# Raw-Bass pre-norm graph layer: layernorm to DRAM scratch, per-row sparse extraction of the adjacency, gather and diagonal matmuls, with a dense fallback loop

A Trainium2 kernel in raw Bass, reviewed for correctness before it was run.

## The reference

~~~python
import numpy as np
import jax
import jax.numpy as jnp
def _softmax(x, axis=-1):
    return jax.nn.softmax(x, axis=axis)
def _gelu(x):
    return jax.nn.gelu(x, approximate=True)
def _silu(x):
    return jax.nn.silu(x)
def _sigmoid(x):
    return jax.nn.sigmoid(x)
def _layernorm(x, axis=-1, eps=1e-5):
    m = jnp.mean(x, axis=axis, keepdims=True)
    v = jnp.var(x, axis=axis, keepdims=True)
    return (x - m) / jnp.sqrt(v + eps)
def _scatter_add(tgt, idx, src, axis=0):
    return tgt.at[idx].add(src)
def _segment_sum(src, seg, n):
    return jax.ops.segment_sum(src, seg, n)
kernel_name = 'mk_adj_preln_d1_adj_512_4799a3'
def setup_inputs(seed: int = 0):
    np.random.seed(seed)
    _w = jnp.asarray
    def _rec_inputs():
        import jax
        import jax.numpy as jnp
        _gk = jax.random.key(seed)
        x = -0.0002928 + 1 * jax.random.normal(jax.random.fold_in(_gk, 1), (8192, 512), jnp.float32)
        _a = jax.random.bernoulli(jax.random.fold_in(_gk, 2), 0.000488281, (8192, 8192))
        _a = jnp.logical_or(_a, jnp.swapaxes(_a, -1, -2))
        _a = jnp.logical_or(_a, jnp.eye(8192, dtype=bool))
        _af = _a.astype(jnp.float32)
        _af = _af * jax.random.uniform(jax.random.fold_in(_gk, 3), (8192, 8192), jnp.float32, 0.05, 5.41998)
        adj = _af
        return x, adj
    x, adj = _rec_inputs()
    def _L0_gnn_setup():
        import jax, jax.numpy as jnp
        import numpy as np
        N = 8192
        D = 512
        EPS = 1e-12
        key = jax.random.key(seed)
        k1, k2 = jax.random.split(key)
        cur = jax.random.normal(k1, (N, D), dtype=jnp.float32)
        incidence_m = jax.random.normal(k2, (N, N), dtype=jnp.float32)
        return {'cur': cur, 'incidence_m': incidence_m}
    _L0_gnn_all = _L0_gnn_setup()
    _L0_gnn_in = {k: v for k, v in _L0_gnn_all.items() if k in ()}
    del _L0_gnn_all
    return {
        "x": x,
        "adj": adj,
    }
def reference(x, adj):
    import jax
    import jax.numpy as jnp
    def _L0_gnn_ref(cur, incidence_m):
        import jax, jax.numpy as jnp
        import numpy as np
        N = 8192
        D = 512
        EPS = 1e-12
        mask = incidence_m > 0
        head = jax.lax.stop_gradient(mask.astype(incidence_m.dtype))
        head = head / jnp.maximum(jnp.sqrt(jnp.sum(head * head, axis=-1, keepdims=True)), EPS)
        inc = incidence_m + head
        edge_fea = inc @ cur
        edge_degree = jnp.sum(inc, axis=-1, keepdims=True)
        return edge_fea / edge_degree
    h = jnp.maximum(_layernorm(x, axis=-1), 0.0)
    x = x + _L0_gnn_ref(h, adj)
    return x
_drawn_inputs = setup_inputs
def setup_inputs(seed=0):
    import zlib
    import numpy as np
    out = dict(_drawn_inputs(seed))
    spreads = {}
    factors = {}
    for name, (base, spread) in spreads.items():
        noise = np.random.default_rng([zlib.crc32(name.encode()), seed]).standard_normal(out[name].shape)
        drawn = base * np.exp(spread * noise) if base else spread * noise
        out[name] = jnp.asarray(drawn.astype(out[name].dtype))
    for name, factor in factors.items():
        out[name] = (out[name] * factor).astype(out[name].dtype)
    return out
~~~

## The kernel

A first version; none has passed the check yet.

The kernel writes relu(layernorm(x)) to a DRAM scratch. For each 128-row tile it takes the top eight values of eight column segments, packs column and value halves into sortable keys, and recovers up to 24 columns and values per row. It gathers those rows of h and sums them in PSUM with matmuls against diagonal matrices of the weights, then divides by the degree and adds the residual. Tiles with a full segment, more than 24 entries or a negative value are listed and recomputed densely at the end.

~~~python
import concourse.bass as bass
from concourse import mybir
from contextlib import ExitStack
P = 128
def add_graph_layer(nc, x, adj, out):
    fp32 = mybir.dt.float32
    bf16 = mybir.dt.bfloat16
    u32 = mybir.dt.uint32
    ALU = mybir.AluOpType
    ACT = mybir.ActivationFunctionType
    AX = mybir.AxisListType
    N, D = x.shape
    TILES = N // P
    EPS_NORM = 1e-5
    EPS_HEAD = 1e-12
    SEGS = 8
    SEG = N // SEGS
    CAND = 8 * SEGS
    QUARTERS = 4
    QCOLS = N // QUARTERS
    SEGS_Q = SEGS // QUARTERS
    SLOTS = 24
    BIAS = 128
    TOP = BIAS + N - 1
    FIXED = 16
    EXTRA = [(16, 18), (18, 20), (20, 24)]
    DIAG_GROUPS = [(0, 8), (8, 16), (16, 24)]
    ROWS = 4
    LN = N // (P * ROWS)
    KB = N // P
    HCH = 8
    NCH = KB // HCH
    x_ln = x.rearrange("(c p j) d -> c p j d", p=P, j=ROWS)
    x_t = x.rearrange("(t p) d -> t p d", p=P)
    out_t = out.rearrange("(t p) d -> t p d", p=P)
    adj_t = adj.rearrange("(t p) n -> t p n", p=P)
    ctx = ExitStack()
    with ctx:
        def sb(name, shape, dt):
            return ctx.enter_context(nc.sbuf_tensor(name, shape, dt))
        def sem(name):
            return ctx.enter_context(nc.semaphore(name))
        h = nc.dram_tensor("h_scratch", [N, D], fp32, kind="Internal").ap()
        h_ln = h.rearrange("(c p j) d -> c p j d", p=P, j=ROWS)
        h_blk = h.rearrange("(c k p) d -> c p k d", p=P, k=HCH)
        A = sb("adj_tile", [P, 2, N], fp32)
        G = sb("gathered", [P, 2, SLOTS, D], fp32)
        diag = sb("diag", [P, 2, SLOTS, P], fp32)
        ident = sb("ident", [P, P], fp32)
        ones = sb("ones", [P, 1], fp32)
        junk = sb("junk", [P, QCOLS], bf16)
        xres = sb("x_residual", [P, 2, D], fp32)
        osb = sb("out_tile", [P, 2, D], fp32)
        cv = sb("cand_value", [P, CAND], fp32)
        ci = sb("cand_index", [P, CAND], u32)
        cpos = sb("cand_positive", [P, CAND], fp32)
        segtab = sb("segment_key", [P, SEGS], fp32)
        key0 = sb("key0", [P, CAND], u32)
        key = sb("key", [P, CAND], u32)
        khi = sb("key_high", [P, CAND], u32)
        klo = sb("key_low", [P, CAND], u32)
        shi = sb("sorted_high", [P, SLOTS], u32)
        slo = sb("sorted_low", [P, SLOTS], u32)
        su = sb("slot_rank", [P, SLOTS], u32)
        sl16 = sb("slot_low16", [P, SLOTS], u32)
        idx = sb("slot_column", [P, 2, SLOTS], u32)
        val = sb("slot_value", [P, 2, SLOTS], u32)
        pos = sb("slot_positive", [P, SLOTS], fp32)
        inc = sb("slot_inc", [P, 2, SLOTS], fp32)
        cnt = sb("count", [P, 2], fp32)
        full = sb("full_segments", [P, 1], fp32)
        fullf = sb("full_flags", [P, SEGS], fp32)
        neg = sb("negatives", [P, 2, QUARTERS], fp32)
        negf = sb("negative_flags", [P, QUARTERS], fp32)
        negs = sb("negative_count", [P, 1], fp32)
        over = sb("overfull", [P, 1], fp32)
        limits = sb("limits", [P, len(EXTRA)], fp32)
        flags = sb("flags", [P, len(EXTRA) + 1], fp32)
        need = sb("need", [1, 2, len(EXTRA) + 1], u32)
        root = sb("root", [P, 2], fp32)
        rootc = sb("root_clamped", [P, 1], fp32)
        head = sb("head", [P, 1], fp32)
        deg = sb("degree", [P, 1], fp32)
        rdeg = sb("inv_degree", [P, 2], fp32)
        tnum = sb("tile_number", [1, TILES], fp32)
        bad = sb("bad", [1, TILES], fp32)
        badk = sb("bad_key", [1, TILES], fp32)
        badl = sb("bad_list", [1, TILES], fp32)
        badu = sb("bad_list_int", [1, TILES], u32)
        badn = sb("bad_number", [1, 1], fp32)
        badnu = sb("bad_number_int", [1, 1], u32)
        xin = A[:, 0, :].rearrange("p (b j d) -> p b j d", b=4, j=ROWS)
        hst = A[:, 1, :].rearrange("p (b j d) -> p b j d", b=4, j=ROWS)
        st = sb("ln_stats", [P, 2, ROWS, 6], fp32)
        mv = sb("ln_mean_var", [P, 2, ROWS, 2], fp32)
        ve = sb("ln_var_eps", [P, 2, ROWS], fp32)
        sd = sb("ln_std", [P, 2, ROWS], fp32)
        rs = sb("ln_rstd", [P, 2, ROWS], fp32)
        nb = sb("ln_bias", [P, 2, ROWS], fp32)
        incT = sb("inc_T", [P, 2, P], fp32)
        dcnt = sb("dense_count", [P, 1], fp32)
        drt = sb("dense_root", [P, 1], fp32)
        drc = sb("dense_root_clamped", [P, 1], fp32)
        dhd = sb("dense_head", [P, 1], fp32)
        ddeg = sb("dense_degree", [P, 1], fp32)
        drd = sb("dense_inv_degree", [P, 1], fp32)
        acc = [ctx.enter_context(nc.psum_tensor(f"acc{b}", [P, D], fp32)) for b in range(2)]
        pflag = ctx.enter_context(nc.psum_tensor("pflag", [P, 512], fp32))
        ptr = [ctx.enter_context(nc.psum_tensor(f"ptr{b}", [P, 512], fp32)) for b in range(2)]
        pdense = ctx.enter_context(nc.psum_tensor("pdense", [P, D], fp32))
        const_step = sem("const_step")
        consts_set = sem("consts_set")
        zeroed = sem("zeroed")
        ln_loaded = [sem(f"ln_loaded{b}") for b in range(4)]
        ln_stat = sem("ln_stat")
        ln_var = sem("ln_var")
        ln_root = sem("ln_root")
        ln_scaled = sem("ln_scaled")
        ln_done = sem("ln_done")
        h_stored = [sem(f"h_stored{b}") for b in range(4)]
        adj_loaded = [[sem(f"adj_loaded{b}{q}") for q in range(QUARTERS)] for b in range(2)]
        x_loaded = [sem(f"x_loaded{b}") for b in range(2)]
        negs_checked = sem("negs_checked")
        vals_found = sem("vals_found")
        idx_found = sem("idx_found")
        pack = sem("pack")
        cols_ready = sem("cols_ready")
        count_ready = sem("count_ready")
        flags_ready = sem("flags_ready")
        flags_summed = sem("flags_summed")
        need_ready = sem("need_ready")
        root_ready = sem("root_ready")
        weigh = sem("weigh")
        inc_ready = sem("inc_ready")
        diag_ready = sem("diag_ready")
        gathered = [[sem(f"gathered{b}{g}") for g in range(2 + len(EXTRA))] for b in range(2)]
        acc_ready = sem("acc_ready")
        out_ready = sem("out_ready")
        out_stored = [sem(f"out_stored{b}") for b in range(2)]
        list_step = sem("list_step")
        list_ready = sem("list_ready")
        d_adj = sem("d_adj")
        d_x = sem("d_x")
        d_h = [sem(f"d_h{b}") for b in range(2)]
        d_step = sem("d_step")
        d_count = sem("d_count")
        d_root = sem("d_root")
        d_inc = sem("d_inc")
        d_tr = sem("d_tr")
        d_copied = sem("d_copied")
        d_mm = sem("d_mm")
        d_out = sem("d_out")
        d_stored = sem("d_stored")
        def hold(eng, signal, value):
            eng.wait_ge(consts_set, 1)
            eng.wait_ge(signal, value)
        block = ctx.enter_context(nc.Block())
        LAST = TILES // 2 - 1
        @block.sync
        def _(sp):
            def ln_load(i, b):
                sp.dma_start(xin[:, b], x_ln[i * 4 + b]).then_inc(ln_loaded[b], 16)
            def ln_store(i, b):
                sp.wait_ge(ln_done, i * 4 + b + 1)
                sp.dma_start(h_ln[i * 4 + b], hst[:, b]).then_inc(h_stored[b], 16)
            for b in range(4):
                ln_load(0, b)
            with sp.Fori(1, LN // 4) as i:
                for b in range(4):
                    ln_store(i - 1, b)
                    ln_load(i, b)
            for b in range(4):
                ln_store(LN // 4 - 1, b)
            def load_tile(i, b, first=False):
                for q in range(QUARTERS):
                    if not first:
                        sp.wait_ge(idx_found, i * (2 * SEGS) + (b - 2) * SEGS + (q + 1) * SEGS_Q)
                        sp.wait_ge(negs_checked, i * (2 * QUARTERS) + (b - 2) * QUARTERS + q + 1)
                    sp.dma_start(A[:, b, q * QCOLS:(q + 1) * QCOLS],
                                 adj_t[i * 2 + b, :, q * QCOLS:(q + 1) * QCOLS]).then_inc(adj_loaded[b][q], 16)
                if not first:
                    sp.wait_ge(out_ready, i * 2 + b - 1)
                sp.dma_start(xres[:, b], x_t[i * 2 + b]).then_inc(x_loaded[b], 16)
            def store_tile(i, b):
                sp.wait_ge(out_ready, i * 2 + b + 1)
                sp.dma_start(out_t[i * 2 + b], osb[:, b]).then_inc(out_stored[b], 16)
            for b in range(4):
                sp.wait_ge(h_stored[b], 16 * (LN // 4))
            for b in range(2):
                load_tile(0, b, first=True)
            with sp.Fori(1, TILES // 2) as i:
                for b in range(2):
                    load_tile(i, b)
                    store_tile(i - 1, b)
            for b in range(2):
                store_tile(LAST, b)
            for b in range(2):
                sp.wait_ge(out_stored[b], 16 * (TILES // 2))
            sp.wait_ge(list_ready, 1)
            n = sp.value_load(badnu[0:1, 0:1], min_val=0, max_val=TILES)
            with sp.If(n > 0):
                with sp.Fori(0, n) as j:
                    t = sp.value_load(badu[0:1, bass.ds(j, 1)], min_val=0, max_val=TILES - 1)
                    hold(sp, d_mm, j * KB)
                    hold(sp, d_stored, j * 16)
                    sp.dma_start(A[:, 0, :], adj_t[t]).then_inc(d_adj, 16)
                    sp.dma_start(xres[:, 0], x_t[t]).then_inc(d_x, 16)
                    for c in range(NCH):
                        if c >= 2:
                            sp.wait_ge(d_mm, j * KB + (c - 1) * HCH)
                        sp.dma_start(G[:, c % 2, 0:HCH, :], h_blk[c]).then_inc(d_h[c % 2], 16)
                    sp.wait_ge(d_out, j + 1)
                    sp.dma_start(out_t[t], osb[:, 0]).then_inc(d_stored, 16)
                hold(sp, d_stored, n * 16)
        @block.gpsimd
        def _(pool):
            steps = [0]
            def step(ins):
                steps[0] += 1
                ins.then_inc(const_step, 1)
                pool.wait_ge(const_step, steps[0])
            step(nc.gpsimd.memset(ident[:], 0.0))
            step(nc.gpsimd.affine_select(out=ident[:], in_=ident[:], compare_op=ALU.not_equal, fill=1.0,
                                         base=0, pattern=[[-1, P]], channel_multiplier=1))
            step(nc.gpsimd.memset(ones[:], 1.0))
            step(nc.gpsimd.iota(tnum[:], pattern=[[1, TILES]], base=1, channel_multiplier=0,
                                allow_small_or_imprecise_dtypes=True))
            for s in range(SEGS):
                step(nc.gpsimd.memset(segtab[:, s:s + 1], float((TOP - SEG * s) * 65536)))
            for k, (lo, _) in enumerate(EXTRA):
                step(nc.gpsimd.memset(limits[:, k:k + 1], float(lo)))
            pool.sem_inc(consts_set, 1)
            nc.gpsimd.memset(G[:, 0], 0.0).then_inc(zeroed, 1)
            nc.gpsimd.memset(G[:, 1], 0.0).then_inc(zeroed, 1)
            pool.wait_ge(zeroed, 2)
            for b in range(4):
                pool.wait_ge(h_stored[b], 16 * (LN // 4))
            def gather(b, s, done):
                nc.gpsimd.indirect_dma_start(
                    out=G[:, b, s, :], out_offset=None, in_=h[:, :],
                    in_offset=bass.IndirectOffsetOnAxis(ap=idx[:, b, s:s + 1], axis=0),
                    bounds_check=N - 1, oob_is_err=False).then_inc(done, 16)
            def gather_tile(i, b, first=False):
                if not first:
                    pool.wait_ge(acc_ready, i * 2 + b - 1)
                hold(pool, cols_ready, i * 2 + b + 1)
                for s in range(FIXED):
                    gather(b, s, gathered[b][s // 8])
                hold(pool, need_ready, i * 2 + b + 1)
                for k, (lo, hi) in enumerate(EXTRA):
                    v = pool.value_load(need[0:1, b, k:k + 1], min_val=0, max_val=P)
                    with pool.If(v > 0):
                        for s in range(lo, hi):
                            gather(b, s, gathered[b][2 + k])
                    with pool.Else():
                        pool.sem_inc(gathered[b][2 + k], 16 * (hi - lo))
            for b in range(2):
                gather_tile(0, b, first=True)
            with pool.Fori(1, TILES // 2) as i:
                for b in range(2):
                    gather_tile(i, b)
        @block.scalar
        def _(act):
            def ln_sqrt(i, b):
                act.wait_ge(ln_var, i * 4 + b + 1)
                nc.scalar.activation(sd[:, b % 2], ve[:, b % 2], ACT.Sqrt).then_inc(ln_root, 1)
            def ln_apply(i, b, first=False):
                act.wait_ge(ln_scaled, i * 4 + b + 1)
                if not first:
                    act.wait_ge(h_stored[b], i * 16)
                for j in range(ROWS):
                    last = nc.scalar.activation(hst[:, b, j], xin[:, b, j], ACT.Relu,
                                                bias=nb[:, b % 2, j:j + 1], scale=rs[:, b % 2, j:j + 1])
                last.then_inc(ln_done, 1)
            for b in range(4):
                ln_sqrt(0, b)
                ln_apply(0, b, first=True)
            with act.Fori(1, LN // 4) as i:
                for b in range(4):
                    ln_sqrt(i, b)
                    ln_apply(i, b)
            act.wait_ge(consts_set, 1)
            def check_tile(i, b):
                for q in range(QUARTERS):
                    act.wait_ge(adj_loaded[b][q], i * 16 + 16)
                    nc.scalar.activation(junk[:], A[:, b, q * QCOLS:(q + 1) * QCOLS], ACT.Relu, scale=-1.0,
                                         accum_out=neg[:, b, q:q + 1]).then_inc(negs_checked, 1)
            def diag_tile(i, b, first=False):
                act.wait_ge(inc_ready, i * 2 + b + 1)
                if not first:
                    act.wait_ge(acc_ready, i * 2 + b - 1)
                for lo, hi in DIAG_GROUPS:
                    for s in range(lo, hi):
                        last = nc.scalar.activation(diag[:, b, s], ident[:], ACT.Copy, scale=inc[:, b, s:s + 1])
                    last.then_inc(diag_ready, 1)
            def root_tile(i, b):
                act.wait_ge(count_ready, i * 2 + b + 1)
                nc.scalar.activation(root[:, b:b + 1], cnt[:, b:b + 1], ACT.Sqrt).then_inc(root_ready, 1)
            check_tile(0, 0)
            root_tile(0, 0)
            check_tile(0, 1)
            diag_tile(0, 0, first=True)
            root_tile(0, 1)
            with act.Fori(1, TILES // 2) as i:
                check_tile(i, 0)
                diag_tile(i - 1, 1)
                root_tile(i, 0)
                check_tile(i, 1)
                diag_tile(i, 0)
                root_tile(i, 1)
            diag_tile(LAST, 1)
            act.wait_ge(list_ready, 1)
            n = act.value_load(badnu[0:1, 0:1], min_val=0, max_val=TILES)
            with act.If(n > 0):
                with act.Fori(0, n) as j:
                    act.wait_ge(d_count, j + 1)
                    nc.scalar.activation(drt[:], dcnt[:], ACT.Sqrt).then_inc(d_root, 1)
        @block.vector
        def _(dve):
            LNS = ROWS + ROWS + 1
            def ln_chunk(i, b):
                base = i * (4 * LNS) + b * LNS
                p = b % 2
                dve.wait_ge(ln_loaded[b], i * 16 + 16)
                for j in range(ROWS):
                    nc.vector.bn_stats(st[:, p, j], xin[:, b, j]).then_inc(ln_stat, 1)
                for j in range(ROWS):
                    hold(dve, ln_stat, base + j + 1)
                    nc.vector.bn_aggr(mv[:, p, j], st[:, p, j]).then_inc(ln_stat, 1)
                dve.wait_ge(ln_stat, base + 2 * ROWS)
                nc.vector.tensor_scalar(ve[:, p], mv[:, p, :, 1], EPS_NORM, None, ALU.add).then_inc(ln_var, 1)
                dve.wait_ge(ln_root, i * 4 + b + 1)
                nc.vector.reciprocal(rs[:, p], sd[:, p]).then_inc(ln_stat, 1)
                dve.wait_ge(ln_stat, base + LNS)
                nc.vector.scalar_tensor_tensor(out=nb[:, p], in0=mv[:, p, :, 0], scalar=-1.0, in1=rs[:, p],
                                               op0=ALU.mult, op1=ALU.mult).then_inc(ln_scaled, 1)
            for b in range(2):
                ln_chunk(0, b)
            for b in range(2, 4):
                dve.wait_ge(ln_done, b - 1)
                ln_chunk(0, b)
            with dve.Fori(1, LN // 4) as i:
                for b in range(4):
                    dve.wait_ge(ln_done, i * 4 + b - 1)
                    ln_chunk(i, b)
            dve.wait_ge(consts_set, 1)
            def find_values(i, b):
                for g in range(SEGS):
                    if g % SEGS_Q == 0:
                        hold(dve, adj_loaded[b][g // SEGS_Q], i * 16 + 16)
                    nc.vector.max(out=cv[:, 8 * g:8 * g + 8],
                                  in_=A[:, b, g * SEG:(g + 1) * SEG]).then_inc(vals_found, 1)
            def find_places(i, b):
                for g in range(SEGS):
                    hold(dve, vals_found, i * (2 * SEGS) + b * SEGS + g + 1)
                    nc.vector.max_index(out=ci[:, 8 * g:8 * g + 8], in_max=cv[:, 8 * g:8 * g + 8],
                                        in_values=A[:, b, g * SEG:(g + 1) * SEG]).then_inc(idx_found, 1)
            PACK = 18
            def pack_tile(i, b):
                base = i * (2 * PACK) + b * PACK
                k = [0]
                def step(ins):
                    k[0] += 1
                    ins.then_inc(pack, 1)
                    return k[0]
                def after(n):
                    hold(dve, pack, base + n)
                khf, klf = khi[:].bitcast(fp32), klo[:].bitcast(fp32)
                shf, slf = shi[:].bitcast(fp32), slo[:].bitcast(fp32)
                cvu = cv[:].bitcast(u32)
                nc.vector.tensor_scalar(cpos[:], cv[:], 0.0, 0.0, ALU.is_gt, ALU.add,
                                        accum_out=cnt[:, b:b + 1]).then_inc(count_ready, 1)
                step(nc.vector.tensor_scalar(fullf[:], cv[:, 7::8], 0.0, 0.0, ALU.is_gt, ALU.add,
                                                      accum_out=full[:]))
                dve.wait_ge(idx_found, i * (2 * SEGS) + (b + 1) * SEGS)
                s_key0 = step(nc.vector.scalar_tensor_tensor(
                    out=key0[:].rearrange("p (s e) -> p s e", e=8), in0=ci[:].rearrange("p (s e) -> p s e", e=8),
                    scalar=-65536.0, in1=segtab[:].unsqueeze(2).broadcast_to([P, SEGS, 8]),
                    op0=ALU.mult, op1=ALU.add))
                dve.wait_ge(count_ready, i * 2 + b + 1)
                after(s_key0)
                s_key = step(nc.vector.tensor_tensor(key[:], key0[:], cpos[:], ALU.mult))
                after(s_key)
                s_hi = step(nc.vector.scalar_tensor_tensor(out=khi[:], in0=cvu, scalar=16, in1=key[:],
                                                           op0=ALU.logical_shift_right, op1=ALU.bitwise_or))
                s_lo = step(nc.vector.scalar_tensor_tensor(out=klo[:], in0=cvu, scalar=65535, in1=key[:],
                                                           op0=ALU.bitwise_and, op1=ALU.bitwise_or))
                for r in range(SLOTS // 8):
                    e = slice(8 * r, 8 * r + 8)
                    after(s_hi)
                    m_hi = step(nc.vector.max(out=shf[:, e], in_=khf))
                    after(s_lo)
                    m_lo = step(nc.vector.max(out=slf[:, e], in_=klf))
                    if r < SLOTS // 8 - 1:
                        after(m_hi)
                        s_hi = step(nc.vector.match_replace(out=khf, in_to_replace=shf[:, e], in_values=khf,
                                                            imm_value=0.0))
                        after(m_lo)
                        s_lo = step(nc.vector.match_replace(out=klf, in_to_replace=slf[:, e], in_values=klf,
                                                            imm_value=0.0))
                after(m_hi)
                s_u = step(nc.vector.tensor_scalar(su[:], shi[:], 16, None, ALU.logical_shift_right))
                after(m_lo)
                s_l = step(nc.vector.tensor_scalar(sl16[:], slo[:], 65535, None, ALU.bitwise_and))
                after(s_u)
                nc.vector.tensor_scalar(idx[:, b], su[:], -1.0, float(TOP), ALU.mult, ALU.add).then_inc(cols_ready, 1)
                after(s_l)
                s_v = step(nc.vector.scalar_tensor_tensor(out=val[:, b], in0=shi[:], scalar=16, in1=sl16[:],
                                                          op0=ALU.logical_shift_left, op1=ALU.bitwise_or))
                assert s_v == PACK
            FLAG = 3
            def flag_tile(i, b):
                base = i * (2 * WEIGH) + b * WEIGH
                dve.wait_ge(negs_checked, i * (2 * QUARTERS) + (b + 1) * QUARTERS)
                nc.vector.tensor_scalar(negf[:], neg[:, b], 0.0, 0.0, ALU.not_equal, ALU.add,
                                        accum_out=negs[:]).then_inc(weigh, 1)
                nc.vector.tensor_scalar(over[:], cnt[:, b:b + 1], float(SLOTS), full[:],
                                        ALU.is_gt, ALU.add).then_inc(weigh, 1)
                nc.vector.tensor_scalar(flags[:, 0:len(EXTRA)], limits[:], cnt[:, b:b + 1], None,
                                        ALU.is_lt).then_inc(weigh, 1)
                dve.wait_ge(weigh, base + FLAG)
                nc.vector.tensor_tensor(flags[:, len(EXTRA):], over[:], negs[:], ALU.add).then_inc(flags_ready, 1)
            WEIGH = FLAG + 4
            def weigh_tile(i, b):
                base = i * (2 * WEIGH) + b * WEIGH + FLAG
                v = val[:, b].bitcast(fp32)
                dve.wait_ge(pack, i * (2 * PACK) + (b + 1) * PACK)
                nc.vector.tensor_scalar(pos[:], v, 0.0, None, ALU.is_gt).then_inc(weigh, 1)
                dve.wait_ge(root_ready, i * 2 + b + 1)
                nc.vector.tensor_scalar(rootc[:], root[:, b:b + 1], EPS_HEAD, None, ALU.max).then_inc(weigh, 1)
                dve.wait_ge(weigh, base + 2)
                nc.vector.reciprocal(head[:], rootc[:]).then_inc(weigh, 1)
                dve.wait_ge(weigh, base + 3)
                nc.vector.scalar_tensor_tensor(out=inc[:, b], in0=pos[:], scalar=head[:], in1=v,
                                               op0=ALU.mult, op1=ALU.add, accum_out=deg[:]).then_inc(inc_ready, 1)
                dve.wait_ge(inc_ready, i * 2 + b + 1)
                nc.vector.reciprocal(rdeg[:, b:b + 1], deg[:]).then_inc(weigh, 1)
            def need_tile(i, b):
                dve.wait_ge(flags_summed, i * 2 + b + 1)
                nc.vector.tensor_copy(need[:, b], pflag[0:1, 0:len(EXTRA) + 1]).then_inc(need_ready, 1)
                nc.vector.tensor_copy(bad[0:1, bass.ds(i * 2 + b, 1)],
                                      pflag[0:1, len(EXTRA):len(EXTRA) + 1]).then_inc(list_step, 1)
            def finish_tile(i, b):
                dve.wait_ge(acc_ready, i * 2 + b + 1)
                dve.wait_ge(weigh, i * (2 * WEIGH) + (b + 1) * WEIGH)
                dve.wait_ge(x_loaded[b], i * 16 + 16)
                dve.wait_ge(out_stored[b], i * 16)
                nc.vector.scalar_tensor_tensor(out=osb[:, b], in0=acc[b][:], scalar=rdeg[:, b:b + 1],
                                               in1=xres[:, b], op0=ALU.mult, op1=ALU.add).then_inc(out_ready, 1)
            find_values(0, 0)
            find_places(0, 0)
            pack_tile(0, 0)
            flag_tile(0, 0)
            find_values(0, 1)
            weigh_tile(0, 0)
            need_tile(0, 0)
            find_places(0, 1)
            pack_tile(0, 1)
            flag_tile(0, 1)
            with dve.Fori(1, TILES // 2) as i:
                find_values(i, 0)
                weigh_tile(i - 1, 1)
                need_tile(i - 1, 1)
                find_places(i, 0)
                finish_tile(i - 1, 0)
                pack_tile(i, 0)
                flag_tile(i, 0)
                find_values(i, 1)
                weigh_tile(i, 0)
                need_tile(i, 0)
                find_places(i, 1)
                finish_tile(i - 1, 1)
                pack_tile(i, 1)
                flag_tile(i, 1)
            weigh_tile(LAST, 1)
            need_tile(LAST, 1)
            finish_tile(LAST, 0)
            finish_tile(LAST, 1)
            steps = [TILES]
            def step(ins):
                steps[0] += 1
                ins.then_inc(list_step, 1)
                dve.wait_ge(list_step, steps[0])
            dve.wait_ge(list_step, TILES)
            step(nc.vector.tensor_scalar(badk[:], bad[:], 0.0, 0.0, ALU.is_gt, ALU.add, accum_out=badn[:]))
            step(nc.vector.tensor_copy(badnu[:], badn[:]))
            step(nc.vector.tensor_tensor(badk[:], badk[:], tnum[:], ALU.mult))
            for r in range(TILES // 8):
                e = slice(8 * r, 8 * r + 8)
                step(nc.vector.max(out=badl[:, e], in_=badk[:]))
                step(nc.vector.match_replace(out=badk[:], in_to_replace=badl[:, e], in_values=badk[:],
                                             imm_value=0.0))
            nc.vector.tensor_scalar(badu[:], badl[:], -1.0, 0.0, ALU.add, ALU.max).then_inc(list_ready, 1)
            dve.wait_ge(list_ready, 1)
            n = dve.value_load(badnu[0:1, 0:1], min_val=0, max_val=TILES)
            D_STEPS = 3
            with dve.If(n > 0):
                with dve.Fori(0, n) as j:
                    dve.wait_ge(d_adj, j * 16 + 16)
                    nc.vector.tensor_scalar(A[:, 1, :], A[:, 0, :], 0.0, 0.0, ALU.is_gt, ALU.add,
                                            accum_out=dcnt[:]).then_inc(d_count, 1)
                    dve.wait_ge(d_root, j + 1)
                    nc.vector.tensor_scalar(drc[:], drt[:], EPS_HEAD, None, ALU.max).then_inc(d_step, 1)
                    dve.wait_ge(d_step, j * D_STEPS + 1)
                    nc.vector.reciprocal(dhd[:], drc[:]).then_inc(d_step, 1)
                    dve.wait_ge(d_step, j * D_STEPS + 2)
                    nc.vector.scalar_tensor_tensor(out=A[:, 0, :], in0=A[:, 1, :], scalar=dhd[:], in1=A[:, 0, :],
                                                   op0=ALU.mult, op1=ALU.add, accum_out=ddeg[:]).then_inc(d_inc, 1)
                    dve.wait_ge(d_inc, j + 1)
                    nc.vector.reciprocal(drd[:], ddeg[:]).then_inc(d_step, 1)
                    for k in range(KB):
                        dve.wait_ge(d_tr, j * KB + k + 1)
                        if k >= 2:
                            dve.wait_ge(d_mm, j * KB + k - 1)
                        nc.vector.tensor_copy(incT[:, k % 2], ptr[k % 2][:, 0:P]).then_inc(d_copied, 1)
                    dve.wait_ge(d_mm, j * KB + KB)
                    dve.wait_ge(d_step, j * D_STEPS + D_STEPS)
                    dve.wait_ge(d_x, j * 16 + 16)
                    nc.vector.scalar_tensor_tensor(out=osb[:, 0], in0=pdense[:], scalar=drd[:], in1=xres[:, 0],
                                                   op0=ALU.mult, op1=ALU.add).then_inc(d_out, 1)
        @block.tensor
        def _(pe):
            pe.wait_ge(consts_set, 1)
            def sum_flags(i, b):
                pe.wait_ge(flags_ready, i * 2 + b + 1)
                nc.tensor.matmul(pflag[0:1, 0:len(EXTRA) + 1], ones[:], flags[:],
                                 start=True, stop=True).then_inc(flags_summed, 1)
            def product(i, b, first=False):
                def add(s):
                    return nc.tensor.matmul(acc[b][:], diag[:, b, s], G[:, b, s],
                                            start=(s == 0), stop=(s == FIXED - 1))
                pe.wait_ge(diag_ready, i * (2 * len(DIAG_GROUPS)) + (b + 1) * len(DIAG_GROUPS))
                if not first:
                    pe.wait_ge(out_ready, i * 2 + b - 1)
                for s in range(FIXED - 1):
                    if s % 8 == 0:
                        pe.wait_ge(gathered[b][s // 8], i * 128 + 128)
                    add(s)
                for k, (lo, hi) in enumerate(EXTRA):
                    pe.wait_ge(gathered[b][2 + k], i * (16 * (hi - lo)) + 16 * (hi - lo))
                    hold(pe, need_ready, i * 2 + b + 1)
                    v = pe.value_load(need[0:1, b, k:k + 1], min_val=0, max_val=P)
                    with pe.If(v > 0):
                        for s in range(lo, hi):
                            add(s)
                add(FIXED - 1).then_inc(acc_ready, 1)
            for b in range(2):
                sum_flags(0, b)
                product(0, b, first=True)
            with pe.Fori(1, TILES // 2) as i:
                for b in range(2):
                    sum_flags(i, b)
                    product(i, b)
            pe.wait_ge(list_ready, 1)
            n = pe.value_load(badnu[0:1, 0:1], min_val=0, max_val=TILES)
            with pe.If(n > 0):
                with pe.Fori(0, n) as j:
                    pe.wait_ge(d_inc, j + 1)
                    for k in range(KB + 1):
                        if k < KB:
                            if k >= 2:
                                pe.wait_ge(d_copied, j * KB + k - 1)
                            nc.tensor.transpose(ptr[k % 2][:, 0:P], A[:, 0, k * P:(k + 1) * P],
                                                ident[:]).then_inc(d_tr, 1)
                        if k >= 1:
                            m = k - 1
                            pe.wait_ge(d_copied, j * KB + m + 1)
                            if m % HCH == 0:
                                pe.wait_ge(d_h[m // HCH % 2], j * (16 * NCH // 2) + 16 * (m // HCH // 2 + 1))
                            nc.tensor.matmul(pdense[:], incT[:, m % 2], G[:, m // HCH % 2, m % HCH],
                                             start=(m == 0), stop=(m == KB - 1)).then_inc(d_mm, 1)
_INS = ['x', 'adj']
_OUTS = [((8192, 512), 'float32')]
def kernel(**inputs):
    import numpy as _np
    import concourse.bacc as _bacc
    from concourse import mybir as _mybir
    from concourse.bass_utils import run_bass_kernel_spmd as _run
    nc = _bacc.Bacc("TRN2", target_bir_lowering=False, num_devices=1)
    arrays, args = {}, []
    for name in _INS:
        a = _np.ascontiguousarray(inputs[name])
        arrays[f"in_{name}_dram"] = a
        args.append(nc.dram_tensor(f"in_{name}_dram", a.shape, _mybir.dt.from_np(a.dtype), kind="ExternalInput").ap())
    for i, (shape, dtype) in enumerate(_OUTS):
        dt = _mybir.dt.from_np(_np.dtype(dtype))
        args.append(nc.dram_tensor(f"out_{i}_dram", shape, dt, kind="ExternalOutput").ap())
    add_graph_layer(nc, *args)
    r = _run(nc, [arrays], core_ids=[0])
    got = tuple(r.results[0][f"out_{i}_dram"] for i in range(len(_OUTS)))
    return got[0]
~~~

## The check

The check is the build for the chip, then a run in the instruction-level simulator with its race detector on. The run must end, and the outputs must be finite and agree with the reference within bounds. The ways it can end:

A. it passes
B. a data race: two accesses to the same memory (SBUF, PSUM or DRAM) that nothing orders, a PSUM bank conflict among them
C. a semaphore race: a wait that different increments can meet, or an increment or clear that is not ordered with a wait and can change what the wait sees
D. deadlock or hang: instructions wait on each other for ever, whether the build finds the cycle, the simulator stops, or the run times out
E. NaN or inf turns up in an output or on the way
F. wrong values: finite, but they differ from the reference by more than the check allows
G. a read of memory that was never written or still holds another tile's data, or an access out of bounds
H. the build refuses the kernel: no space, an operand or instruction that the hardware rules do not allow, or a check of the builder such as low-precision accumulation
I. the chip stops the program with an error

## The review, before the run

**Layernorm.** Chunk c reuses the `b % 2` statistics only after `ln_done` shows chunk c-2 finished. `ln_stat` rises 4+4+1 = 9 per chunk, matching `LNS`. `hst[:, b]` is rewritten after `h_stored[b] >= i*16`. `A` passes to adjacency tiles only after all four `h_stored` reach 64. Safe.

**Adjacency slots.** With T = 2i+b, the reload of quarter q waits for `idx_found >= 8(T-2)+2(q+1)` and `negs_checked >= 4(T-2)+q+1`. Both readers of that quarter are covered.

**Counts.** `pack` has 18 steps: 5 to `s_lo`, then 4+4+2 in the rounds, then 3. `weigh` has 3+4 = 7, and flag and weigh strictly alternate per tile. `gathered[b][0..1]` gains 128 per tile. The extra groups gain `16*(hi-lo)` in either branch of `If`/`Else`.

**Two-slot buffers.**
- `G` waits `acc_ready >= T-1`, as does `diag`.
- `acc` waits `out_ready >= T-1`.
- `osb` waits `out_stored[b] >= i*16`.
- `idx` is rewritten after `finish_tile(T-2)`, hence after its gathers.
- `need[:, b]` is rewritten after `flags_summed` of T, which follows PE's loads for T-2. Pool's loads are covered because PE waited on every `gathered` group.
- `neg[:, b]` is rewritten by ACT after `root_tile(T-1)`, whose `count_ready` follows `flag_tile(T-2)` on DVE.

**Single buffers.** `flags` and `pflag` alternate through `flags_ready` and `flags_summed`, and `need_tile(T)` precedes `flag_tile(T+1)`. `cv`, `ci`, `key`, `khi` and `klo` have their reads waited on before the next tile. `su` is read by the `idx` write, which signals only `cols_ready`; the later waited `s_v` covers it if DVE retires in order.

**Deadlock.** SP issues all quarters before waiting for the older `out_ready`. `finish_tile(i-1, 0)` needs only tile 2i and older work. `need_tile(i, 0)` needs `product(i-1, 1)`, whose diagonal ACT builds before `check_tile(i, 1)`. No cycle found, including the tail after the loops.

**Keys.** (8319-c)·65536 has a 14-bit factor and is exact in fp32. `BIAS = 128` keeps every valid packed key a normal float. Keys are distinct, so both halves sort identically. Empty slots give index 8319, beyond `bounds_check=N - 1`; their rows keep zeroed or stale finite data and meet weight 0.

**Dense path.** Rows average about nine entries, but eight in one 1024-column segment should occur about once in the matrix, so this loop probably runs. `d_mm`, `d_copied`, `d_h` (64 per trip per half) and `d_step` (3 per trip) agree with their waits. SP waits for all `out_stored` before overwriting an output tile. `A`, `xres` and `osb` reuse is held by `d_mm` and `d_stored`. The transpose banks and `incT` alternate with correct waits.

**Space.** SBUF comes to roughly 207.5 kB per partition. The Trainium skill's "SBUF — State Buffer" gives about 208 KiB (212,992 bytes) usable, so it fits with a thin margin. PSUM uses six banks, and concurrent engines use different ones.

**PSUM accumulation.** Each product opens its bank with `start=(s == 0)` and issues slot 15 last, after the optional slots. This matches the accumulation rule in the Trainium skill's "PSUM — Partial Sum Buffer".

**Least trust.** Same-engine order is relied on without a wait. ACT overwrites `junk` four times per tile, `last.then_inc` stands for a whole run of activations, and the `bad` copy out of `pflag` is covered only by a later DVE signal. These are WAW, WAR or completion-order cases on a FIFO engine, not reads of a fresh result; fresh DVE results are all waited for. Next is the integer immediate in `scalar_tensor_tensor` with `logical_shift_right` and `bitwise_or`. The skill's DVE scalar-operand page says immediates stay raw in bit mode, so it should hold if the builder encodes the integer.

A 0.57, B 0.12, C 0.04, D 0.05, E 0.02, F 0.06, G 0.03, H 0.10, I 0.01

Forecast: A

## The result

The version failed with a data race.

~~~text
RaceCondition: Single-core race (core 0)
WRITE(junk) without proper synchronization with prior op WRITE(junk) which is Activation instruction #81, but this WRITE is only synchronized with Activation instructions through #80.
Prior Instruction I-987 : ACT Activation wait:S[adj_loaded00]>=16 out=[dt.bfloat16@junk_set:[[2048, 128], [1, 2048]], dt.float32@negatives_set:[[8, 128], [1, 1]]] in=[dt.float32@adj_tile_set:[[16384, 128], [1, 2048]], 0, -1, 0] func=ActivationFunctionType.Relu  update:S[negs_checked]++1
Current Instruction I-989 : ACT Activation wait:S[adj_loaded01]>=16 out=[dt.bfloat16@junk_set:[[2048, 128], [1, 2048]], dt.float32@negatives_set+1:[[8, 128], [1, 1]]] in=[dt.float32@adj_tile_set+2048:[[16384, 128], [1, 2048]], 0, -1, 0] func=ActivationFunctionType.Relu  update:S[negs_checked]++1
~~~

## The repair

A later version passed the same check. Against the failing version:

~~~diff
--- before.py
+++ after.py
@@ -48,7 +48,7 @@
         diag = sb("diag", [P, 2, SLOTS, P], fp32)
         ident = sb("ident", [P, P], fp32)
         ones = sb("ones", [P, 1], fp32)
-        junk = sb("junk", [P, QCOLS], bf16)
+        junk = sb("junk", [P, 2, QCOLS], bf16)
         xres = sb("x_residual", [P, 2, D], fp32)
         osb = sb("out_tile", [P, 2, D], fp32)
         cv = sb("cand_value", [P, CAND], fp32)
@@ -76,7 +76,8 @@
         over = sb("overfull", [P, 1], fp32)
         limits = sb("limits", [P, len(EXTRA)], fp32)
         flags = sb("flags", [P, len(EXTRA) + 1], fp32)
-        need = sb("need", [1, 2, len(EXTRA) + 1], u32)
+        need = sb("need", [1, 2, 2 * len(EXTRA)], u32)
+        used = sb("used", [1, 2, len(EXTRA)], fp32)
         root = sb("root", [P, 2], fp32)
         rootc = sb("root_clamped", [P, 1], fp32)
         head = sb("head", [P, 1], fp32)
@@ -109,6 +110,7 @@
         ptr = [ctx.enter_context(nc.psum_tensor(f"ptr{b}", [P, 512], fp32)) for b in range(2)]
         pdense = ctx.enter_context(nc.psum_tensor("pdense", [P, D], fp32))
         const_step = sem("const_step")
+        passed = sem("passed")
         consts_set = sem("consts_set")
         zeroed = sem("zeroed")
         ln_loaded = [sem(f"ln_loaded{b}") for b in range(4)]
@@ -128,6 +130,7 @@
         count_ready = sem("count_ready")
         flags_ready = sem("flags_ready")
         flags_summed = sem("flags_summed")
+        used_counted = sem("used_counted")
         need_ready = sem("need_ready")
         root_ready = sem("root_ready")
         weigh = sem("weigh")
@@ -152,8 +155,8 @@
         d_out = sem("d_out")
         d_stored = sem("d_stored")
         def hold(eng, signal, value):
-            eng.wait_ge(consts_set, 1)
             eng.wait_ge(signal, value)
+            eng.sem_inc(passed, 1)
         block = ctx.enter_context(nc.Block())
         LAST = TILES // 2 - 1
         @block.sync
@@ -174,7 +177,7 @@
             def load_tile(i, b, first=False):
                 for q in range(QUARTERS):
                     if not first:
-                        sp.wait_ge(idx_found, i * (2 * SEGS) + (b - 2) * SEGS + (q + 1) * SEGS_Q)
+                        hold(sp, idx_found, i * (2 * SEGS) + (b - 2) * SEGS + (q + 1) * SEGS_Q)
                         sp.wait_ge(negs_checked, i * (2 * QUARTERS) + (b - 2) * QUARTERS + q + 1)
                     sp.dma_start(A[:, b, q * QCOLS:(q + 1) * QCOLS],
                                  adj_t[i * 2 + b, :, q * QCOLS:(q + 1) * QCOLS]).then_inc(adj_loaded[b][q], 16)
@@ -223,6 +226,7 @@
             step(nc.gpsimd.affine_select(out=ident[:], in_=ident[:], compare_op=ALU.not_equal, fill=1.0,
                                          base=0, pattern=[[-1, P]], channel_multiplier=1))
             step(nc.gpsimd.memset(ones[:], 1.0))
+            step(nc.gpsimd.memset(used[:], 0.0))
             step(nc.gpsimd.iota(tnum[:], pattern=[[1, TILES]], base=1, channel_multiplier=0,
                                 allow_small_or_imprecise_dtypes=True))
             for s in range(SEGS):
@@ -246,14 +250,12 @@
                 hold(pool, cols_ready, i * 2 + b + 1)
                 for s in range(FIXED):
                     gather(b, s, gathered[b][s // 8])
-                hold(pool, need_ready, i * 2 + b + 1)
+                hold(pool, need_ready, i * 4 + b * 2 + 2)
                 for k, (lo, hi) in enumerate(EXTRA):
                     v = pool.value_load(need[0:1, b, k:k + 1], min_val=0, max_val=P)
                     with pool.If(v > 0):
                         for s in range(lo, hi):
                             gather(b, s, gathered[b][2 + k])
-                    with pool.Else():
-                        pool.sem_inc(gathered[b][2 + k], 16 * (hi - lo))
             for b in range(2):
                 gather_tile(0, b, first=True)
             with pool.Fori(1, TILES // 2) as i:
@@ -280,10 +282,12 @@
                     ln_sqrt(i, b)
                     ln_apply(i, b)
             act.wait_ge(consts_set, 1)
-            def check_tile(i, b):
+            def check_tile(i, b, first=False):
                 for q in range(QUARTERS):
+                    if not first or q >= 2:
+                        act.wait_ge(negs_checked, i * (2 * QUARTERS) + b * QUARTERS + q - 1)
                     act.wait_ge(adj_loaded[b][q], i * 16 + 16)
-                    nc.scalar.activation(junk[:], A[:, b, q * QCOLS:(q + 1) * QCOLS], ACT.Relu, scale=-1.0,
+                    nc.scalar.activation(junk[:, q % 2], A[:, b, q * QCOLS:(q + 1) * QCOLS], ACT.Relu, scale=-1.0,
                                          accum_out=neg[:, b, q:q + 1]).then_inc(negs_checked, 1)
             def diag_tile(i, b, first=False):
                 act.wait_ge(inc_ready, i * 2 + b + 1)
@@ -296,7 +300,7 @@
             def root_tile(i, b):
                 act.wait_ge(count_ready, i * 2 + b + 1)
                 nc.scalar.activation(root[:, b:b + 1], cnt[:, b:b + 1], ACT.Sqrt).then_inc(root_ready, 1)
-            check_tile(0, 0)
+            check_tile(0, 0, first=True)
             root_tile(0, 0)
             check_tile(0, 1)
             diag_tile(0, 0, first=True)
@@ -437,7 +441,11 @@
                 nc.vector.reciprocal(rdeg[:, b:b + 1], deg[:]).then_inc(weigh, 1)
             def need_tile(i, b):
                 dve.wait_ge(flags_summed, i * 2 + b + 1)
-                nc.vector.tensor_copy(need[:, b], pflag[0:1, 0:len(EXTRA) + 1]).then_inc(need_ready, 1)
+                nc.vector.scalar_tensor_tensor(out=used[:, b], in0=pflag[0:1, 0:len(EXTRA)], scalar=0.0,
+                                               in1=used[:, b], op0=ALU.is_gt, op1=ALU.add).then_inc(used_counted, 1)
+                nc.vector.tensor_copy(need[:, b, 0:len(EXTRA)], pflag[0:1, 0:len(EXTRA)]).then_inc(need_ready, 1)
+                dve.wait_ge(used_counted, i * 2 + b + 1)
+                nc.vector.tensor_copy(need[:, b, len(EXTRA):], used[:, b]).then_inc(need_ready, 1)
                 nc.vector.tensor_copy(bad[0:1, bass.ds(i * 2 + b, 1)],
                                       pflag[0:1, len(EXTRA):len(EXTRA) + 1]).then_inc(list_step, 1)
             def finish_tile(i, b):
@@ -537,10 +545,12 @@
                         pe.wait_ge(gathered[b][s // 8], i * 128 + 128)
                     add(s)
                 for k, (lo, hi) in enumerate(EXTRA):
-                    pe.wait_ge(gathered[b][2 + k], i * (16 * (hi - lo)) + 16 * (hi - lo))
-                    hold(pe, need_ready, i * 2 + b + 1)
+                    hold(pe, need_ready, i * 4 + b * 2 + 2)
                     v = pe.value_load(need[0:1, b, k:k + 1], min_val=0, max_val=P)
                     with pe.If(v > 0):
+                        uses = pe.value_load(need[0:1, b, len(EXTRA) + k:len(EXTRA) + k + 1], min_val=1,
+                                             max_val=TILES // 2)
+                        pe.wait_ge(gathered[b][2 + k], uses * (16 * (hi - lo)))
                         for s in range(lo, hi):
                             add(s)
                 add(FIXED - 1).then_inc(acc_ready, 1)
~~~

## Which parts matter

Each of these was run through the same check:

- only the part of the repair at lines 51 to 79 (from `junk = sb("junk", [P, QCOLS], bf16)`) of the failing version: was refused by the build ("AssertionError: activation free size mismatch: AP[0] has 4096 elements per partition, AP[1] has 2048 elements per partition /   line 589, in kernel: add_graph_layer(nc, *args) /   line 263, in add_graph_layer: @block.scalar")
- only the part of the repair at lines 112 to 131 (from `consts_set = sem("consts_set")`) of the failing version: failed with a data race, as before
- only the part of the repair at lines 255 to 286 (from `with pool.Else():`) of the failing version: was refused by the build ("AssertionError: activation free size mismatch: AP[0] has 1 elements per partition, AP[1] has 2048 elements per partition /   line 588, in kernel: add_graph_layer(nc, *args) /   line 260, in add_graph_layer: @block.scalar")
- the repair without its part at lines 155 to 177 (from `eng.wait_ge(consts_set, 1)`) of the failing version: passed the check
- the repair without its part at lines 226 to 249 (from `step(nc.gpsimd.iota(tnum[:], pattern=[[1, TILES]], base=1, channel_mul`) of the failing version: read memory that it had not written, or went out of bounds ("RuntimeError: Attempt to read data for sbuf tensor used (id: 40) accessed memory that's uninitialized")
- the repair without its part at lines 299 to 544 (from `check_tile(0, 0)`) of the failing version: was refused by the build ("AssertionError: tensor_copy free size mismatch: AP[0] has 6 elements per partition, AP[1] has 4 elements per partition /   line 592, in kernel: add_graph_layer(nc, *args) /   line 322, in add_graph_layer: @block.vector")

## Why

**The fault.** `junk` is one buffer, `junk = sb("junk", [P, QCOLS], bf16)`. `check_tile` writes all of it once per quarter, four times per tile, with `nc.scalar.activation(junk[:], A[:, b, q * QCOLS:(q + 1) * QCOLS], ACT.Relu, scale=-1.0,`. Between two of these writes within a tile ACT waits only for `act.wait_ge(adj_loaded[b][q], i * 16 + 16)`. That shows a DMA has landed. It does not show that the previous activation has finished.

Each activation in `check_tile` increments `negs_checked`, but in the failing version only SP and DVE wait on that semaphore. ACT never does.

**How the message arises.** The layernorm has `LN = N // (P * ROWS)` = 16 chunks. Each chunk runs one Sqrt and four Relu activations on ACT, so there are 80 in all. Activation #81 is therefore the first of `check_tile(0, 0)`. The tool agrees: I-987 waits on `adj_loaded00` at 16 and writes `negatives_set`, which is tile 0, quarter 0. I-989 waits on `adj_loaded01` at 16 and writes `negatives_set+1`, which is quarter 1.

The bound of #80 follows from SP's waits. SP waits for all `h_stored`, whose DMAs follow `ln_done`, before it issues any adjacency load. The `first=True` loads wait for nothing later. So `adj_loaded01` proves ACT complete through #80 and says nothing about #81. Two whole-buffer writes of `junk` stand unordered.

Later tiles have the same gap inside the tile. From tile 2 on, the loads wait for `negs_checked` from two tiles earlier, not for the preceding quarter.

**What removes it.** Two edits work together. `junk` becomes `[P, 2, QCOLS]` and is written at `junk[:, q % 2]`. `check_tile` gains `act.wait_ge(negs_checked, i * (2 * QUARTERS) + b * QUARTERS + q - 1)`.

Number the writes n = 8i + 4b + q from 0. Write n uses slot n % 2, and write n-2 was the last to use that slot. The wait for n-1 increments shows that writes 0 to n-2 are done. Writes 0 and 1 have no predecessor in their slots, so `first` skips their waits. This is a real order through a semaphore and does not merely silence the check. Two slots let neighbouring writes overlap without touching the same bytes.

**What the runs of parts show.**
- The part with the buffer shape, alone, is refused: `junk[:]` then has 4096 elements against 2048.
- The part with the new `check_tile`, alone, is refused: on the old shape `junk[:, q % 2]` is one element.
- The new semaphore declarations alone leave the race as before.
- The repair without the change to `hold` and its use in `load_tile` passes, so that change is not needed to remove the fault.
- The repair without the part that holds `step(nc.gpsimd.memset(used[:], 0.0))` reads unwritten `used`. That memset serves the new counter, not the race.
- The repair without its last part is refused because `need` has changed shape (6 elements against 4).

**What is not settled.** The removal of `pool.Else()`, the `used` counters, the doubled `need_ready` counts and PE's moved wait do not touch `junk`. No run separates them from the `junk` edits. The simulator stopped at its first report, so a second fault in the `If`/`Else` increments is neither shown nor excluded. The `junk` edits alone, with the old `need` scheme kept, were not run. One buffer with a wait for all n earlier increments should also order the writes (not run).

## On a chip

Probably no harm to the result: nothing in the kernel reads `junk`, and the sums that are used go to separate elements `neg[:, b, q:q + 1]`, so the order in which the `junk` writes land cannot reach an output. This rests on the code; no chip run is shown.

## The review in hindsight

The review found the place and then excused it. It wrote that "ACT overwrites `junk` four times per tile" and dismissed this with "These are WAW, WAR or completion-order cases on a FIFO engine, not reads of a fresh result". It assumed, without checking, that in-order issue on one engine orders two writes for the race detector. The detector reports writes as well as reads, and for this pair it did not take issue order on ACT as proof of completion.

The code gave the answer before any run. A search for waits on `negs_checked` finds them on SP and DVE and none on ACT. The only wait between two `junk` writes of one tile is on `adj_loaded[b][q]`. Following that semaphore back through `load_tile(0, b, first=True)` and `h_stored` ends at the last layernorm activation, the 80th, so the first `junk` write is not covered.

The argument that no fresh result is read bears on whether the output can be wrong. It does not bear on whether this check passes, and the review let the first stand for the second. It gave B 0.12 and still forecast A. Its view that `su` and the `bad` copy would not trip the check is consistent with the repair, which keeps both and passes.

## What to carry to other kernels

In hand-synchronised code checked by a race detector, treat a scratch output that nobody reads like any other buffer. Matmuls apart, each new write of the same bytes needs a wait or an explicit drain that proves the previous write complete, even when both are on one engine. For such a pair, trace the waits between the two instructions back to the last completion they prove. A DMA-arrival wait does not by itself cover the engine's own previous instruction. When a rotating buffer cures this, check that the slot index and the waited count name the same earlier write.
